# A change to a kernel

A Trainium2 kernel in raw Bass. Each change is traced through the code before it is run; then its result is given, and at the end why.

## The inputs

From the reference program:

~~~python
kernel_name = 'mk_lm_tower_d1_tok_ids1024_r4_3a3f6a'
~~~

The reference program's inputs, by name, type and shape:

~~~text
x: int32 [4, 512]
L0_tok_W: float32 [50257, 256]
L0_attn_Wq: float32 [256, 256]
L0_attn_bq: float32 [256]
L0_attn_Wk: float32 [256, 256]
L0_attn_bk: float32 [256]
L0_attn_Wv: float32 [256, 256]
L0_attn_bv: float32 [256]
L0_attn_Wo: float32 [256, 256]
L0_attn_bo: float32 [256]
L0_ffn_W_qkv: float32 [256, 768]
L0_ffn_b_qkv: float32 [768]
L0_ffn_W_gate: float32 [256, 8]
L0_ffn_b_gate: float32 [8]
L0_ffn_W_experts: float32 [8, 256, 256]
L0_ffn_b_experts: float32 [8, 256]
~~~

## The kernel

This version passes the check below. Parts that the changes do not touch are left out, as marked.

~~~python
from contextlib import ExitStack
import numpy as np
import concourse.bass as bass
from concourse import mybir
F32 = mybir.dt.float32
BF16 = mybir.dt.bfloat16
I32 = mybir.dt.int32
U32 = mybir.dt.uint32
ALU = mybir.AluOpType
ACT = mybir.ActivationFunctionType
AX = mybir.AxisListType
P = 128
B = 4
T = 512
NT = T // P
D = 256
NC = D // P
H = 16
HD = D // H
G = 4
GH = H // G
E = 8
TOP_K = 2
PARTS = 3
K_OF_Q = (3, 2, 1)
NB = sum(K_OF_Q)
SHIFT_ROW = NB * HD
KROWS = SHIFT_ROW + 2
VW = 32
VSTRIDE = 20
VCOLS = (H - 1) * VSTRIDE + VW
# ... lines 32 to 36 left out
LOCAL, FULL = 0, 1
LEAD = (7, 6)
TILES = (2, 4)
MAXIMA = (3, 4)
# ... lines 41 to 69 stand in the diff
TILE_JOBS = EXPERT_TILES // 2
BLOCKS = 2 * NT * 2
# ... lines 72 to 76 left out
def at(b, per_batch, k):
    return b * per_batch + k
def summed_before(per_stage):
    return [sum(per_stage[STAGES[i][0]] for i in range(s)) for s in range(len(STAGES) + 1)]
# ... lines 81 to 86 stand in the diff
        return (0, P) if w == 0 else (P, 3 * P)
    return (w % 2) * 2 * P, (w % 2 + 1) * 2 * P
def maxima_up_to(s, k):
    return MAXIMA_BEFORE[s] + (k + 1 if STAGES[s][0] == FULL else k + 1 + k // 2 + 1)
# ... lines 91 to 93 left out
def rows_beside(s, u):
    kind = STAGES[s][0]
# ... lines 96 to 100 left out
    after = STAGES[s + 1][0]
    first, end = (-(-TILES[after] * LEAD[after] * (head - H + j) // LEAD[kind]) for j in (0, 1))
# ... lines 103 to 119 left out
def output_turned(s, u):
    kind = STAGES[s][0]
    if u == 1 and s > 0:
        return G * s - 1
# ... lines 124 to 138 stand in the diff
            jobs += [("eb", b, j) for j in range(2) if step == EB_STEP[j]]
    if what == "out":
        jobs += [("ao", b, c) for c in range(NC) if step == AO_STEP[c]]
        jobs += [("wo", b, j) for j in range(2) if step == WO_STEP[j]]
# ... lines 143 to 148 left out
def half_slot_jobs(s, t):
    if s > START and t < 0:
        s, t = s - 1, HALF_SLOTS + t
        if s == START:
            return []
    jobs = [("shift", 0, 0)] if s == START and t == START_SHIFT else []
    if s > START:
        if t % 2 == shift_half(s, t // 2) and shift_turned(s, t // 2) is not None:
            jobs.append(("shift", shift_turned(s, t // 2), 0))
        if t % 2 == 1 and output_turned(s, t // 2) is not None:
            jobs.append(("o", output_turned(s, t // 2), 0))
    for what, b, first in PREPS[s]:
        jobs += prep_jobs(what, b, t - first)
    return [job for job in jobs if job[0] not in READ_LATER] + [job for job in jobs if job[0] in READ_LATER]
# ... lines 163 to 169 stand in the diff
def tower(nc, x, tok_w, wq, bq, wk, bk, wv, bv, wo, bo, wqkv, bqkv, wg, bg, wexp, bexp, out):
    with ExitStack() as ctx:
        def sb(name, shape, dt=F32):
            return ctx.enter_context(nc.sbuf_tensor(name, shape, dt))
        def sem(name):
            return ctx.enter_context(nc.semaphore(name))
# ... lines 176 to 181 left out
        AOT = xT_local
        w_q = sb("w_q", [P, NC, D])
# ... lines 184 to 191 stand in the diff
        ys = [sb(f"ys{k}", [P, 2, D]) for k in range(Y_RING)]
        qk_bias = [sb(f"qk_bias{k}", [P, 2, NC]) for k in (0, 1)]
        v_bias = [sb(f"v_bias{k}", [P, D]) for k in (0, 1)]
        o_bias = sb("o_bias", [P, D])
        gate_bias = sb("gate_bias", [P, E])
# ... lines 197 to 199 left out
        QS = [sb(f"QS{k}", [P, H, T], BF16) for k in (0, 1)]
        KS = [sb(f"KS{k}", [P, H, T], BF16) for k in (0, 1)]
        VS = [sb(f"VS{k}", [P, NT, VCOLS]) for k in range(3)]
        prob = sb("prob", [P, 2, GH, T])
        prob_local = prob[:, :, :, :].rearrange("p s i (a w) -> p s a i w", a=2)
        OT = sb("OT", [P, T])
        AO = sb("AO", [P, NT, D])
# ... lines 207 to 225 left out
        logit = sb("logit", [P, NT, E])
        neg_top = sb("neg_top", [P, NT])
        gexp = sb("gexp", [P, NT, E])
        gden = sb("gden", [P, NT])
        grec = sb("grec", [P, NT])
        above = sb("above", [P, NT, E, E])
        equal = sb("equal", [P, NT, E, E])
        combT = sb("combT", [E, T])
        before = sb("before", [P, E, E])
        rank = sb("rank", [P, NT, E])
# ... lines 236 to 239 left out
        picked = sb("picked", [P, PAIR_TILES, TOP_K, E])
        weight = [sb(f"weight{k}", [P, PAIR_TILES, TOP_K]) for k in (0, 1)]
# ... lines 242 to 245 left out
        tile_no = sb("tile_no", [P, EXPERT_TILES])
        tile_slot = sb("tile_slot", [P, EXPERT_TILES])
        row_no = sb("row_no", [P, 1])
        over = sb("over", [P, E, BLOCKS])
        blocks = sb("blocks", [P, E])
        earlier = sb("earlier", [P, E, E])
        base = sb("base", [P, E])
        position = sb("position", [P, PAIR_TILES, E])
        slot_f = sb("slot_f", [P, PAIR_TILES, TOP_K])
        slots = [sb(f"slots{k}", [P, PAIR_TILES, TOP_K], I32) for k in (0, 1)]
        ends = sb("ends", [P, E])
        ended = sb("ended", [P, EXPERT_TILES, E])
        tile_expert = sb("tile_expert", [P, EXPERT_TILES])
        tile_row = sb("tile_row", [P, EXPERT_TILES])
        w_rows = sb("w_rows", [P, EXPERT_TILES], I32)
        SC = [ctx.enter_context(nc.psum_tensor(f"SC{i}", [P, T], F32)) for i in (0, 1)]
        ST = [ctx.enter_context(nc.psum_tensor(f"ST{i}", [P, T], F32)) for i in range(3)]
        OB = ctx.enter_context(nc.psum_tensor("OB", [P, T], F32))
# ... lines 264 to 270 left out
        s_w2 = sem("other_weights_loaded")
# ... lines 272 to 281 left out
        s_xT = sem("xT")
# ... lines 283 to 287 left out
        s_v_ps = sem("v_in_psum")
        s_v = sem("v")
# ... lines 290 to 306 left out
        s_hb = sem("bo_added")
        s_ao_ps = sem("AO_turned")
# ... lines 309 to 315 stand in the diff
        s_comb_ps = sem("comb_turned")
        s_combT = sem("combT")
# ... lines 318 to 320 left out
        s_no = sem("numbers_as_floats")
# ... lines 322 to 342 left out
        def bank_of(job):
            return R[JOB[job] % 2]
        def xT_of(p):
            return xT_local if STAGES[p][0] == LOCAL else xT_full
# ... lines 347 to 354 left out
        def _(sp):
            sp.dma_start(ids[:, :], x).then_inc(s_ids, 16)
            for dst, src in ((w_q, wq), (w_k, wk), (w_v, wv)):
                sp.dma_start(dst[:, :, :], src.rearrange("(c p) n -> p c n", p=P)).then_inc(s_w, 16)
            for j, src in enumerate((bq, bk)):
                for c in range(NC):
                    sp.dma_start(qk_bias[LOCAL][:, j, c:c + 1], src[c * P:(c + 1) * P].unsqueeze(1)).then_inc(s_w, 16)
            for dst, src in ((v_bias[LOCAL], bv), (o_bias, bo)):
# ... lines 363 to 370 stand in the diff
                        .then_inc(s_w2, 16)
            sp.dma_start(v_bias[FULL][:, :], bqkv[2 * D:3 * D].rearrange("(a n) -> a n", a=1).to_broadcast([P, D]))\
                .then_inc(s_w2, 16)
            sp.dma_start(gate_bias[:, :], bg.rearrange("(a n) -> a n", a=1).to_broadcast([P, E])).then_inc(s_w2, 16)
            sp.dma_start(exp_bias[:, :], bexp).then_inc(s_w2, 16)
# ... lines 376 to 381 left out
            def stack(p, m, a, of_k, written):
# ... lines 383 to 386 left out
                heads, n = slice(8 * m, 8 * (m + 1)), K_OF_Q[a]
# ... lines 388 to 399 left out
            def write_out(b):
                sp.wait_ge(s_yadd, at(b, G, G))
                sp.wait_ge(s_moe, at(b, 2 * NT, 2 * NT))
                sp.dma_start(out_v[b], h[:, b * NT:(b + 1) * NT, :]).then_inc(s_out, 16)
# ... lines 404 to 412 stand in the diff
                        if step == LOAD_STEP + 2 * i:
                            load_sorted(b, i)
                        if step == STORE_STEP + 2 * i:
                            store_outputs(b, i)
            def zero_sorted(j):
                sp.dma_start(x_sorted[j * P:(j + 1) * P, :], ys[0][:, 0, :]).then_inc(s_filled, 16)
            def load_sorted(q, i):
                n = at(q, TILE_JOBS, i)
                if i == 0:
                    for b in (2 * q, 2 * q + 1):
                        sp.wait_ge(s_sorted[b], 16 * NT * TOP_K)
                if n >= X_RING:
                    sp.wait_ge(s_xs_ps, n - X_RING + 1)
# ... lines 426 to 428 left out
            def store_outputs(q, i):
                n = at(q, TILE_JOBS, i)
# ... lines 431 to 443 stand in the diff
                kind, b = STAGES[s]
                for u in range(UNITS):
                    if shift_turned(s, u) is not None:
                        shift_rows(shift_turned(s, u))
                    if s < LAST and STACK_SLOT <= u < STACK_SLOT + 2 * STACK_PIECES:
                        piece = u - STACK_SLOT
                        sp.wait_ge(s_st_ps, SCORES_BEFORE[s] + BANKS[kind] * u + 1)
# ... lines 451 to 468 left out
        def _(pool):
# ... lines 470 to 503 left out
            def sort_rows(q, n):
# ... lines 505 to 510 left out
                pool.indirect_dma_start(
                    x_sorted, bass.IndirectOffsetOnAxis(ap=slots[q][:, b % 2 * NT + t, k:k + 1].bitcast(U32), axis=0),
                    xn_of(STAGE[FULL, b])[:, t, :], None).then_inc(s_sorted[b], 16)
            def gather_weights(q, j):
                n = at(q, EXPERT_TILES, j)
                if j == 0:
# ... lines 517 to 523 stand in the diff
                    w_exp[n % W_RING][:, :, :].rearrange("p c n -> p (c n)"), None,
                    wexp.rearrange("e (p c) n -> (e p) (c n)", c=NC),
                    bass.IndirectOffsetOnAxis(ap=w_rows[:, j:j + 1].bitcast(U32), axis=0),
                ).then_inc(s_w_exp[n % W_RING], 16)
            def gather_outputs(b, t):
                q, n = b // 2, b * NT + t
# ... lines 530 to 537 stand in the diff
                    for k in range(Y_RING):
# ... lines 539 to 565 left out
            def add_attention(b, g):
# ... lines 567 to 572 left out
                pool.tensor_tensor(rows, rows, AF[:, :, columns], ALU.add).then_inc(s_yadd, 1)
            def prep(what, b, step):
                if what in ("local", "full"):
                    p = STAGE[(LOCAL, FULL)[what == "full"], b]
# ... lines 577 to 585 stand in the diff
                        if step == SCATTER_STEP + n // SCATTERS[b]:
                            sort_rows(b, n)
                if what == "experts":
                    for j in range(EXPERT_TILES):
                        if step == W_STEP + j:
# ... lines 591 to 597 stand in the diff
                    gather(2)
# ... lines 599 to 621 left out
        def _(act):
# ... lines 623 to 632 left out
            def copy_x(p, c):
                kind, b = STAGES[p]
# ... lines 635 to 642 stand in the diff
                    act.wait_ge(s_qk_ps, at(p, 4, 0))
                act.copy(xT_of(p)[:, c, :], bank_of(("x", p, c))[:, :]).then_inc(s_xT, 1)
            def copy_AO(b, c):
                act.wait_ge(s_ao_ps, at(b, NC, c + 1))
                if b in (0, 2):
                    act.wait_ge(s_qk_ps, at(STAGE[LOCAL, b // 2 + 2], 4, 4))
# ... lines 649 to 686 left out
            def prep(what, b, step):
                if what in ("local", "full"):
                    p = STAGE[(LOCAL, FULL)[what == "full"], b]
                    for c in range(NC):
# ... lines 691 to 703 stand in the diff
                        if b > 0:
                            act.wait_ge(s_eb_ps, at(b, 2, 0))
                        act.copy(combT[:, :], bank_of(("comb", b, 0))[0:E, :]).then_inc(s_combT, 1)
# ... lines 707 to 710 left out
                if what == "experts":
                    for i in range(TILE_JOBS):
                        if step == 2 * i:
                            copy_sorted(b, i)
# ... lines 715 to 721 stand in the diff
                    prep(what, b, t - first)
            act.wait_ge(s_w2, 16 * OTHER_LOADS)
# ... lines 724 to 744 left out
        def _(dve):
# ... lines 746 to 775 left out
            def leave_rest(p, i):
# ... lines 777 to 780 left out
                dve.scalar_tensor_tensor(out=rest[:, i % 2, :], in0=bank_of(("q", p, i))[:, :],
                                         scalar=qk_bias[kind][:, i % 2, i // 2:i // 2 + 1],
                                         in1=parts[:, i, 0, :], op0=ALU.add, op1=ALU.subtract)\
# ... lines 784 to 797 stand in the diff
                head, i = k // n, k % n
                r = ROWS_BEFORE[s] + k
                own_max, bank = neg_max[s % 2], SC[r % 2]
                dve.wait_ge(s_sc_ps, r + 1)
                if kind == FULL:
                    dve.tensor_reduce(own_max[:, i, head:head + 1], bank[:, :], AX.X, ALU.max,
                                      negate=True).then_inc(s_max, 1)
                elif i == 0:
                    for w in (0, 1):
                        first, last = window_columns(w)
                        dve.tensor_reduce(own_max[:, w, head:head + 1], bank[:, first:last], AX.X, ALU.max,
                                          negate=True).then_inc(s_max, 1)
# ... lines 810 to 844 left out
            def add_projected(b, j):
# ... lines 846 to 848 left out
                dve.tensor_tensor(rows, bank_of(("wo", b, j))[:, :].rearrange("p (t n) -> p t n", t=2), rows,
                                  ALU.add).then_inc(s_h2, 1)
            def gate_step(b, ins, k):
# ... lines 852 to 885 stand in the diff
                    q, tiles = b // 2, slice(b % 2 * NT, (b % 2 + 1) * NT)
                    dve.wait_ge(s_comb, b + 1)
                    if q > 0:
                        dve.wait_ge(s_route_ps, q)
# ... lines 890 to 936 stand in the diff
                dve.tensor_tensor(rows, bank_of(("eb", b, j))[:, :].rearrange("p (t n) -> p t n", t=2), rows,
                                  ALU.add).then_inc(s_yb, 1)
            def keep_outputs(q, i):
                n = at(q, TILE_JOBS, i)
                dve.wait_ge(s_ex_ps, n + 1)
                if n == 0:
                    dve.wait_ge(s_filled, 16 * EXPERT_TILES)
# ... lines 944 to 960 left out
            def prep(what, b, step):
                if what in ("local", "full"):
# ... lines 963 to 967 left out
                        mean_var(p)
# ... lines 969 to 979 stand in the diff
                    for j in range(2):
                        if what == "full" and step == EB_STEP[j]:
# ... lines 982 to 1007 left out
                set_ones(k)
# ... lines 1009 to 1015 stand in the diff
                for u in range(UNITS):
# ... lines 1017 to 1026 left out
        def _(pe):
            def claim(job):
                n = JOB[job]
                if n >= 2:
                    name, of, i = JOBS[n - 2]
                    if name == "shift":
                        pe.wait_ge(s_shT, of + 1)
                    if name == "o":
                        pe.wait_ge(s_norm, of + 1)
                    if name == "x":
                        pe.wait_ge(s_xT, at(of, NC, i + 1))
# ... lines 1038 to 1050 stand in the diff
                        pe.wait_ge(s_yb, at(of, 2, i + 1))
                    if name == "route":
                        pe.wait_ge(s_route, routed(of, 5))
                    if name == "xs":
                        pe.wait_ge(s_xsT, at(of, TILE_JOBS, i + 1))
                    if name == "ex":
                        pe.wait_ge(s_ys, at(of, TILE_JOBS, i + 1))
                return bank_of(job)
# ... lines 1059 to 1061 left out
            def turn_x(p, c):
                bank = claim(("x", p, c))
                for t in range(NT):
                    pe.wait_ge(s_xn, at(p, NT, t + 1))
                    mm = pe.transpose(bank[:, t * P:(t + 1) * P], xn_of(p)[:, t, c * P:(c + 1) * P], ident[:, :])
                mm.then_inc(s_x_ps, 1)
            def project_qk(p, i, between):
                kind = STAGES[p][0]
                bank = claim(("q", p, i))
                pe.wait_ge(s_xT, at(p, NC, NC))
                j, m = i % 2, i // 2
                for c in range(NC):
                    w = (w_q, w_k)[j][:, c, m * P:(m + 1) * P] if kind == LOCAL else \
                        w_qkv[:, c, j * D + m * P:j * D + (m + 1) * P]
                    if c == 1:
                        between()
                    mm = pe.matmul(bank[:, :], w, xT_of(p)[:, c, :], start=(c == 0), stop=(c == NC - 1))
                mm.then_inc(s_qk_ps, 1)
# ... lines 1080 to 1102 stand in the diff
                for t in range(NT):
                    mm = pe.transpose(bank[0:E, t * P:(t + 1) * P], comb[b % 2][:, t, :], ident[:, :])
                mm.then_inc(s_comb_ps, 1)
            def expert_bias(b, j):
                bank = claim(("eb", b, j))
                pe.wait_ge(s_combT, b + 1)
                for t in (2 * j, 2 * j + 1):
                    mm = pe.matmul(bank[:, (t % 2) * D:(t % 2 + 1) * D], combT[:, t * P:(t + 1) * P], exp_bias[:, :],
                                   start=True, stop=True)
                mm.then_inc(s_eb_ps, 1)
            def turn_AO(b, c):
                bank = claim(("ao", b, c))
                pe.wait_ge(s_norm, G * STAGE[LOCAL, b] + 2 * (c + 1))
                for t in range(NT):
                    mm = pe.transpose(bank[:, t * P:(t + 1) * P], AO[:, t, c * P:(c + 1) * P], ident[:, :])
# ... lines 1118 to 1165 left out
            def turn_shift(group):
                turned = claim(("shift", group, 0))[:, :].bitcast(BF16)
                pe.wait_ge(s_sh, group + 1)
                for t in range(NT):
                    mm = pe.transpose(turned[0:2 * GH, t * P:(t + 1) * P], shift[:, t, :], ident_bf[:, :])
                mm.then_inc(s_shT_ps, 1)
            def turn_O(group):
                bank = claim(("o", group, 0))
                pe.wait_ge(s_OT, group + 1)
                for t in range(NT):
                    mm = pe.transpose(bank[:, t * P:(t + 1) * P], OT[:, t * P:(t + 1) * P], ident[:, :])
                mm.then_inc(s_OT_ps, 1)
            def half_slot(s, t, rows):
                rows = list(rows)
# ... lines 1180 to 1186 stand in the diff
                        turn_O(of)
                    if name == "x":
                        turn_x(of, i)
                    if name == "q":
                        project_qk(of, i, between)
                    if name == "v":
                        project_v(of, i, between)
                    if name == "ao":
# ... lines 1195 to 1202 stand in the diff
                        expert_bias(of, i)
                    if name == "route":
                        count_rows(of)
# ... lines 1206 to 1232 left out
            def scores(s, u, e):
# ... lines 1234 to 1240 left out
                keys, bank, Q, K = slice(kt * P, (kt + 1) * P), ST[n % 3], QS[s % 2], KS[s % 2]
                if kind == FULL:
                    mm = pe.matmul(bank[:, :], K[0:KROWS, g * GH + e, keys], Q[0:KROWS, g * GH + e, :],
                                   start=True, stop=True)
                else:
                    w = 2 * P if kt < NT - 1 else P
                    for i in range(2):
                        head = g * GH + 2 * e + i
                        mm = pe.matmul(bank[:, i * 2 * P:i * 2 * P + w], K[0:KROWS, head, keys],
                                       Q[0:KROWS, head, kt * P:kt * P + w], start=(i == 0), stop=(i == 1),
                                       skip_group_check=True)
                mm.then_inc(s_st_ps, 1)
            def times_v(s, u):
                kind = STAGES[s][0]
                g, kt = u // NT, u % NT
                if kind == LOCAL:
# ... lines 1257 to 1264 stand in the diff
                columns = slice(0, T) if kind == FULL else slice(kt * P, kt * P + w)
                for i in range(GH):
                    p_of = prob[:, u % 2, i, :] if kind == FULL else prob_local[:, u % 2, u // 2 % 2, i, 0:w]
                    v = (g * GH + i) * VSTRIDE
                    mm = pe.matmul(OB[VW * i:VW * (i + 1), columns], VS[s % 3][:, kt, v:v + VW], p_of,
                                   start=(kt == 0), stop=(kt == NT - 1), skip_group_check=True)
                mm.then_inc(s_pv, 1)
            def slot(s, u):
# ... lines 1273 to 1288 left out
                if kind == LOCAL and u == UNITS - 1:
                    times_v(s, u - 1)
# ... lines 1291 to 1297 stand in the diff
            for s in range(len(STAGES)):
                for u in range(UNITS):
# ... lines 1300 to 1305 left out
def kernel(**inputs):
# ... lines 1307 to 1310 left out
    for name in _INS:
# ... lines 1312 to 1316 left out
        args.append(nc.dram_tensor(f"in_{name}", a.shape, mybir.dt.from_np(a.dtype), kind="ExternalInput").ap())
# ... lines 1318 to 1321 left out
~~~

## The check

Each version is built for the chip and then run in the instruction-level simulator with its race detector on. The run must end, and the outputs must be finite and agree with the reference within bounds. A version can fail by a data race, a semaphore race, a deadlock, NaN or inf, wrong values, a read of memory that it has not written, or a refusal by the build. The simulator fills memory that was never written with NaN and refuses most reads of bytes that still belong to an earlier tile. The race detector takes semaphore waits and drains, with what follows from them, as order. Queue order serves between TensorE's matmuls and transposes, except in the row-tile case below; on another engine it does not order a compute instruction's write after an earlier compute instruction's read, whatever the distance. It also counts as data races, when nothing orders them, two engines on one PSUM bank and 32-partition quadrant, reads included; two matmuls from different row tiles of one tiling mode into one bank and quadrant; and two Pool instructions in which different Q7 cores both read or both write the same 16 partitions, the cores being counted from each operand's start partition. A wait on an engine's compute instruction covers its earlier compute instructions. Most reads of SBUF or PSUM bytes last written under another tensor's name are refused, padding included.

## Change 1, to the kernel above

~~~diff
--- before.py
+++ after.py
@@ -41,29 +41,30 @@
 BANKS = (2, 4)
 PV_LAG = (2, 1)
 WARM = 11
-START_ROWS, START_SHIFT = 21, 27
+START_ROWS, START_SHIFT = 27, 32
 STAGES = ((LOCAL, 0), (LOCAL, 1), (LOCAL, 2), (FULL, 0), (LOCAL, 3), (FULL, 1), (FULL, 2), (FULL, 3))
 LAST = len(STAGES) - 1
 STAGE = {kb: s for s, kb in enumerate(STAGES)}
 START = -1
 PREPS = {
-    START: (("local", 0, 0), ("local", 1, 12)),
+    START: (("local", 0, 0), ("local", 1, 15)),
     0: (("local", 2, 1),),
     1: (("out", 0, 0), ("full", 0, 9)),
-    2: (("out", 1, 0), ("local", 3, 9)),
-    3: (("out", 2, 0), ("full", 1, 9), ("route", 0, 31)),
-    4: (("route", 0, -1), ("full", 2, 1), ("experts", 0, 25)),
-    5: (("experts", 0, -7), ("out", 3, 0), ("full", 3, 9), ("route", 1, 31)),
-    6: (("route", 1, -1), ("combine", 0, 10), ("combine", 1, 14), ("experts", 1, 15)),
-    7: (("experts", 1, -17), ("combine", 2, 12), ("combine", 3, 16)),
+    2: (("full", 0, -23), ("out", 1, 0), ("local", 3, 9)),
+    3: (("out", 2, 0), ("full", 1, 9)),
+    4: (("full", 1, -23), ("route", 0, 1), ("full", 2, 1), ("experts", 0, 25)),
+    5: (("experts", 0, -7), ("out", 3, 0), ("full", 3, 9)),
+    6: (("full", 3, -23), ("route", 1, 1), ("combine", 0, 10), ("combine", 1, 14), ("experts", 1, 17)),
+    7: (("experts", 1, -15), ("combine", 2, 14), ("combine", 3, 18)),
 }
+START_SLOTS = 36
 HALF_SLOTS = 2 * UNITS
 X_STEP = (6, 7)
-Q_STEP = (9, 11, 13, 15)
-V_STEP = (10, 12)
-GATE_STEP, COMB_STEP, EB_STEP = 8, 18, (19, 20)
+Q_STEPS = {"first": (9, 10, 11, 12), "later": (9, 11, 13, 15)}
+V_STEPS = {"first": (13, 14), LOCAL: (10, 12), FULL: (8, 8, 9, 10)}
+GATE_STEP, COMB_STEP, EB_STEP = 10, 22, (24, 26)
 AO_STEP, WO_STEP = (2, 6), (8, 9)
-GATE_STEPS = 13
+GATE_STEPS = 16
 READ_LATER = ("q", "ex", "o")
 PAIR_TILES = 2 * NT
 EXPERT_TILES = 2 * PAIR_TILES + E
@@ -81,6 +82,7 @@
 ROWS_BEFORE = summed_before([H * n for n in TILES])
 MAXIMA_BEFORE = summed_before([H * n for n in MAXIMA])
 SCORES_BEFORE = summed_before([UNITS * n for n in BANKS])
+V_BEFORE = summed_before([len(V_STEPS[kind]) for kind in (LOCAL, FULL)])
 MASKS_BEFORE = summed_before([UNITS, 0])
 def window_columns(w):
     if w < 2:
@@ -124,15 +126,17 @@
     if u % 4 == 2 - kind and u > 4:
         return G * s + u // 4 - 1
     return None
+def q_step(p):
+    return Q_STEPS["first" if p == 0 else "later"]
+def v_step(p):
+    return V_STEPS["first" if p == 0 else STAGES[p][0]]
 def prep_jobs(what, b, step):
     jobs = []
     if what in ("local", "full"):
         p = STAGE[(LOCAL, FULL)[what == "full"], b]
         jobs += [("x", p, c) for c in range(NC) if step == X_STEP[c]]
-        if what == "full" and step == GATE_STEP:
-            jobs.append(("gate", b, 0))
-        jobs += [("q", p, i) for i in range(4) if step == Q_STEP[i]]
-        jobs += [("v", p, j) for j in range(2) if step == V_STEP[j]]
+        jobs += [("q", p, i) for i in range(4) if step == q_step(p)[i]]
+        jobs += [("v", p, j) for j, first in enumerate(v_step(p)) if step == first]
         if what == "full" and step == COMB_STEP:
             jobs.append(("comb", b, 0))
         if what == "full":
@@ -163,7 +167,7 @@
 def all_jobs():
     jobs = []
     for s in range(START, len(STAGES)):
-        jobs += [job for t in range(HALF_SLOTS) for job in half_slot_jobs(s, t)]
+        jobs += [job for t in range(START_SLOTS if s == START else HALF_SLOTS) for job in half_slot_jobs(s, t)]
     return jobs + [("o", G * len(STAGES) - 1, 0)]
 JOBS = all_jobs()
 JOB = {job: n for n, job in enumerate(JOBS)}
@@ -184,8 +188,7 @@
         w_k = sb("w_k", [P, NC, D])
         w_v = sb("w_v", [P, NC, D])
         w_o = sb("w_o", [P, NC, D])
-        w_qkv = sb("w_qkv", [P, NC, 3 * D])
-        w_gate = sb("w_gate", [P, NC, E])
+        w_qkv = sb("w_qkv", [P, NC, 3 * D + E])
         w_exp = [w_q, w_k, w_v] + [sb(f"w_exp{k}", [P, NC, D]) for k in range(W_RING - 3)]
         xs = [sb(f"xs{k}", [P, 2, D]) for k in range(X_RING)]
         xsT = [sb(f"xsT{k}", [P, 2 * NC * P]) for k in (0, 1)]
@@ -309,7 +312,6 @@
         s_ao = sem("AOT")
         s_wo_ps = sem("projected")
         s_h2 = sem("h2")
-        s_gate_ps = sem("gate_in_psum")
         s_gs = sem("gate_steps")
         s_gexp = sem("gate_exp")
         s_comb = sem("comb")
@@ -363,8 +365,8 @@
                 sp.dma_start(dst[:, :], src.rearrange("(a n) -> a n", a=1).to_broadcast([P, D])).then_inc(s_w, 16)
             sp.wait_ge(s_rows[0], 16 * NT)
             sp.dma_start(w_o[:, :, :], wo.rearrange("(c p) n -> p c n", p=P)).then_inc(s_w2, 16)
-            sp.dma_start(w_qkv[:, :, :], wqkv.rearrange("(c p) n -> p c n", p=P)).then_inc(s_w2, 16)
-            sp.dma_start(w_gate[:, :, :], wg.rearrange("(c p) n -> p c n", p=P)).then_inc(s_w2, 16)
+            sp.dma_start(w_qkv[:, :, 0:3 * D], wqkv.rearrange("(c p) n -> p c n", p=P)).then_inc(s_w2, 16)
+            sp.dma_start(w_qkv[:, :, 3 * D:3 * D + E], wg.rearrange("(c p) n -> p c n", p=P)).then_inc(s_w2, 16)
             for j in range(2):
                 for c in range(NC):
                     sp.dma_start(qk_bias[FULL][:, j, c:c + 1], bqkv[j * D + c * P:j * D + (c + 1) * P].unsqueeze(1))\
@@ -404,9 +406,9 @@
             def prep(what, b, step):
                 if what in ("local", "full"):
                     p = STAGE[(LOCAL, FULL)[what == "full"], b]
-                    if step == Q_STEP[1] + 4:
+                    if step == q_step(p)[1] + 4:
                         write_parts(p, 0)
-                    if step == Q_STEP[3] + 4:
+                    if step == q_step(p)[3] + 4:
                         write_parts(p, 1)
                 if what == "experts":
                     for i in range(TILE_JOBS):
@@ -431,13 +433,13 @@
                 sp.wait_ge(s_ys, n + 1)
                 sp.dma_start(y_sorted[q][2 * i * P:2 * (i + 1) * P, :].rearrange("(j p) d -> p j d", p=P),
                              ys[n % Y_RING][:, :, :]).then_inc(s_stored[n % Y_RING], 16)
-            for t in range(HALF_SLOTS):
+            for t in range(START_SLOTS):
                 if t == START_SHIFT:
                     shift_rows(0)
                 for what, b, first in PREPS[START]:
                     prep(what, b, t - first)
                     for m in range(2):
-                        if b == 0 and t - first == Q_STEP[2 * m + 1] + 4:
+                        if b == 0 and t - first == q_step(0)[2 * m + 1] + 4:
                             for piece in range(STACK_PIECES):
                                 stack(0, m, piece // 2, piece % 2, 1)
             for s in range(len(STAGES)):
@@ -517,7 +519,7 @@
                     pool.wait_ge(s_route, routed(q, 13))
                 if n == 0:
                     pool.wait_ge(s_qk_ps, at(STAGE[LOCAL, B - 1], 4, 4))
-                    pool.wait_ge(s_v_ps, at(STAGE[LOCAL, B - 1], 2, 2))
+                    pool.wait_ge(s_v_ps, V_BEFORE[STAGE[LOCAL, B - 1] + 1])
                 if n >= W_RING:
                     pool.wait_ge(s_ex_ps, (n - W_RING) // 2 + 1)
                 pool.indirect_dma_start(
@@ -530,8 +532,7 @@
                 if n == 0:
                     p = STAGE[FULL, B - 1]
                     pool.wait_ge(s_wo_ps, at(B - 1, 2, 2))
-                    pool.wait_ge(s_gate_ps, B)
-                    pool.wait_ge(s_v_ps, at(p, 2, 2))
+                    pool.wait_ge(s_v_ps, V_BEFORE[p + 1])
                     pool.wait_ge(s_qk_ps, at(p, 4, 4))
                     pool.wait_ge(s_part2, at(p, 4, 4))
                 if b % 2 == 0 and t == 0:
@@ -577,9 +578,9 @@
                     if step == 1:
                         inv_std(p)
                     for i in range(4):
-                        if step == Q_STEP[i] + 3:
+                        if step == q_step(p)[i] + 3:
                             third_part(p, i)
-                    if what == "local" and step == Q_STEP[3] + 4:
+                    if what == "local" and step == q_step(p)[3] + 4:
                         add_bo(b)
                 if what == "route":
                     for n in range(PAIR_TILES * TOP_K):
@@ -591,7 +592,7 @@
                             gather_weights(b, j)
                 if what == "combine" and 0 <= step < NT:
                     gather_outputs(b, step)
-            for t in range(HALF_SLOTS):
+            for t in range(START_SLOTS):
                 if t == 2:
                     gather(1)
                 if t == 8:
@@ -635,8 +636,7 @@
                 act.wait_ge(s_x_ps, at(p, NC, c + 1))
                 if kind == FULL and b > 0:
                     act.wait_ge(s_qk_ps, at(STAGE[FULL, b - 1], 4, 4))
-                    act.wait_ge(s_v_ps, at(STAGE[FULL, b - 1], 2, 2))
-                    act.wait_ge(s_gate_ps, b)
+                    act.wait_ge(s_v_ps, V_BEFORE[STAGE[FULL, b - 1] + 1])
                 if kind == LOCAL and b == 3:
                     act.wait_ge(s_wo_ps, at(1, 2, 2))
                 elif kind == LOCAL and b > 0:
@@ -691,13 +691,13 @@
                         if step == X_STEP[c]:
                             copy_x(p, c)
                     if what == "full" and step == GATE_STEP + 1:
-                        act.wait_ge(s_gs, at(b, GATE_STEPS, 3))
+                        act.wait_ge(s_gs, at(b, GATE_STEPS, 6))
                         act.activation(gexp[:, :, :], logit[:, :, :], ACT.Exp).then_inc(s_gexp, 1)
                     for i in range(4):
-                        if step == Q_STEP[i] + 2:
+                        if step == q_step(p)[i] + 2:
                             second_part(p, i)
                     for i in range(4):
-                        if step == Q_STEP[i]:
+                        if step == q_step(p)[i]:
                             first_part(p, i)
                     if what == "full" and step == COMB_STEP:
                         act.wait_ge(s_comb_ps, b + 1)
@@ -715,7 +715,7 @@
             act.wait_ge(s_zero, 2)
             act.activation(first_exp[:, :], eps[:, :], ACT.Exp)
             act.wait_ge(s_w, 16 * QK_LOADS)
-            for t in range(HALF_SLOTS):
+            for t in range(START_SLOTS):
                 if t == START_SHIFT:
                     copy_shift(0)
                 for what, b, first in PREPS[START]:
@@ -784,14 +784,17 @@
                     .then_inc(s_rest, 1)
             def store_v(p, j):
                 kind = STAGES[p][0]
-                dve.wait_ge(s_v_ps, at(p, 2, j + 1))
+                dve.wait_ge(s_v_ps, V_BEFORE[p] + j + 1)
                 if p >= 3:
                     dve.wait_ge(s_pv, UNITS * (p - 2))
-                heads = VS[p % 3][:, 2 * j:2 * j + 2, 0:H * VSTRIDE].rearrange("p t (n v) -> p t n v", n=H)
+                bank, tiles = bank_of(("v", p, j)), 1 if kind == FULL else 2
+                heads = VS[p % 3][:, tiles * j:tiles * (j + 1), 0:H * VSTRIDE].rearrange("p t (n v) -> p t n v", n=H)
                 dve.tensor_tensor(heads[:, :, :, 0:HD],
-                                  bank_of(("v", p, j))[:, :].rearrange("p (t n d) -> p t n d", t=2, n=H),
+                                  bank[:, 0:tiles * D].rearrange("p (t n d) -> p t n d", t=tiles, n=H),
                                   v_bias[kind][:, :].rearrange("p (o n d) -> p o n d", o=1, n=H)
-                                  .to_broadcast([P, 2, H, HD]), ALU.add).then_inc(s_v, 1)
+                                  .to_broadcast([P, tiles, H, HD]), ALU.add).then_inc(s_v, 1)
+                if kind == FULL:
+                    dve.tensor_tensor(logit[:, j, :], bank[:, D:D + E], gate_bias[:, :], ALU.add).then_inc(s_gs, 1)
             def maxima(s, k):
                 kind = STAGES[s][0]
                 n = TILES[kind]
@@ -852,34 +855,31 @@
                 ins.then_inc(s_gs, 1)
                 dve.wait_ge(s_gs, at(b, GATE_STEPS, k))
             def gate_logits(b):
-                dve.wait_ge(s_gate_ps, b + 1)
-                gate_step(b, dve.tensor_tensor(
-                    logit[:, :, :], bank_of(("gate", b, 0))[:, 0:NT * E].rearrange("p (t e) -> p t e", t=NT),
-                    gate_bias[:, :].unsqueeze(1).to_broadcast([P, NT, E]), ALU.add), 1)
-                gate_step(b, dve.tensor_reduce(neg_top[:, :], logit[:, :, :], AX.X, ALU.max, negate=True), 2)
+                dve.wait_ge(s_gs, at(b, GATE_STEPS, NT))
+                gate_step(b, dve.tensor_reduce(neg_top[:, :], logit[:, :, :], AX.X, ALU.max, negate=True), 5)
                 gate_step(b, dve.tensor_tensor(logit[:, :, :], logit[:, :, :],
-                                               neg_top[:, :].unsqueeze(2).to_broadcast([P, NT, E]), ALU.add), 3)
+                                               neg_top[:, :].unsqueeze(2).to_broadcast([P, NT, E]), ALU.add), 6)
             def gate_weights(b, quarter):
                 by_e = gexp[:, :, :].unsqueeze(3).to_broadcast([P, NT, E, E])
                 by_j = gexp[:, :, :].unsqueeze(2).to_broadcast([P, NT, E, E])
                 if quarter == 0:
                     dve.wait_ge(s_gexp, b + 1)
-                    gate_step(b, dve.tensor_reduce(gden[:, :], gexp[:, :, :], AX.X, ALU.add), 4)
+                    gate_step(b, dve.tensor_reduce(gden[:, :], gexp[:, :, :], AX.X, ALU.add), 7)
                     dve.reciprocal(grec[:, :], gden[:, :])
                     dve.tensor_tensor(above[:, :, :, :], by_j, by_e, ALU.is_gt)
                 if quarter == 1:
-                    gate_step(b, dve.tensor_tensor(equal[:, :, :, :], by_j, by_e, ALU.is_equal), 5)
+                    gate_step(b, dve.tensor_tensor(equal[:, :, :, :], by_j, by_e, ALU.is_equal), 8)
                     gate_step(b, dve.tensor_tensor(equal[:, :, :, :], equal[:, :, :, :],
                                                    before[:, :, :].unsqueeze(1).to_broadcast([P, NT, E, E]),
-                                                   ALU.mult), 6)
+                                                   ALU.mult), 9)
                 if quarter == 2:
                     gate_step(b, dve.tensor_tensor(above[:, :, :, :], above[:, :, :, :], equal[:, :, :, :],
-                                                   ALU.add), 7)
-                    gate_step(b, dve.tensor_reduce(rank[:, :, :], above[:, :, :, :], AX.X, ALU.add), 8)
+                                                   ALU.add), 10)
+                    gate_step(b, dve.tensor_reduce(rank[:, :, :], above[:, :, :, :], AX.X, ALU.add), 11)
                 if quarter == 3:
                     gate_step(b, dve.scalar_tensor_tensor(out=chosen[:, :, :], in0=rank[:, :, :],
                                                           scalar=TOP_K - 0.5, in1=gexp[:, :, :], op0=ALU.is_lt,
-                                                          op1=ALU.mult), 9)
+                                                          op1=ALU.mult), 12)
                     dve.tensor_tensor(comb[b % 2][:, :, :], chosen[:, :, :],
                                       grec[:, :].unsqueeze(2).to_broadcast([P, NT, E]), ALU.mult).then_inc(s_comb, 1)
                 if quarter == 4:
@@ -890,47 +890,47 @@
                     dve.tensor_scalar(sel[:, tiles, :], rank[:, :, :], TOP_K - 0.5, None, ALU.is_lt).then_inc(s_sel, 1)
                     for k in range(TOP_K):
                         gate_step(b, dve.tensor_scalar(pick[:, tiles, k, :], rank[:, :, :], float(k), None,
-                                                       ALU.is_equal), 10 + k)
+                                                       ALU.is_equal), 13 + k)
                     gate_step(b, dve.tensor_tensor(picked[:, tiles, :, :], pick[:, tiles, :, :],
                                                    comb[b % 2][:, :, :].unsqueeze(2).to_broadcast([P, NT, TOP_K, E]),
-                                                   ALU.mult), 12)
-                    gate_step(b, dve.tensor_reduce(weight[q][:, tiles, :], picked[:, tiles, :, :], AX.X, ALU.add), 13)
+                                                   ALU.mult), 15)
+                    gate_step(b, dve.tensor_reduce(weight[q][:, tiles, :], picked[:, tiles, :, :], AX.X, ALU.add), 16)
             def route_step(q, ins, k):
                 ins.then_inc(s_route, 1)
                 dve.wait_ge(s_route, routed(q, k))
             def expert_blocks(q):
                 dve.wait_ge(s_route_ps, q + 1)
                 if q == 0:
-                    dve.wait_ge(s_no, 5)
+                    dve.wait_ge(s_no, 8)
                 cols = bank_of(("route", q, 0))[:, 0:(PAIR_TILES + 1) * E].rearrange("p (t e) -> p t e", e=E)
                 route_step(q, dve.tensor_tensor(
                     over[:, :, :], cols[:, PAIR_TILES, :].unsqueeze(2).to_broadcast([P, E, BLOCKS]),
                     tile_slot[:, 0:BLOCKS].unsqueeze(1).to_broadcast([P, E, BLOCKS]), ALU.is_gt), 1)
-                route_step(q, dve.tensor_reduce(blocks[:, :], over[:, :, :], AX.X, ALU.add), 2)
+                route_step(q, dve.tensor_reduce(blocks[:, :], over[:, :, :], AX.X, ALU.add), 5)
                 route_step(q, dve.tensor_tensor(earlier[:, :, :], before[:, :, :],
-                                                blocks[:, :].unsqueeze(1).to_broadcast([P, E, E]), ALU.mult), 3)
-                route_step(q, dve.tensor_reduce(base[:, :], earlier[:, :, :], AX.X, ALU.add), 4)
+                                                blocks[:, :].unsqueeze(1).to_broadcast([P, E, E]), ALU.mult), 6)
+                route_step(q, dve.tensor_reduce(base[:, :], earlier[:, :, :], AX.X, ALU.add), 7)
                 route_step(q, dve.scalar_tensor_tensor(
                     out=position[:, :, :], in0=base[:, :].unsqueeze(1).to_broadcast([P, PAIR_TILES, E]),
-                    scalar=float(P), in1=cols[:, 0:PAIR_TILES, :], op0=ALU.mult, op1=ALU.add), 5)
+                    scalar=float(P), in1=cols[:, 0:PAIR_TILES, :], op0=ALU.mult, op1=ALU.add), 8)
             def row_slots(q):
                 route_step(q, dve.tensor_tensor(
                     picked[:, :, :, :], pick[:, :, :, :],
-                    position[:, :, :].unsqueeze(2).to_broadcast([P, PAIR_TILES, TOP_K, E]), ALU.mult), 6)
-                route_step(q, dve.tensor_reduce(slot_f[:, :, :], picked[:, :, :, :], AX.X, ALU.add), 7)
-                route_step(q, dve.tensor_copy(slots[q][:, :, :], slot_f[:, :, :]), 8)
+                    position[:, :, :].unsqueeze(2).to_broadcast([P, PAIR_TILES, TOP_K, E]), ALU.mult), 9)
+                route_step(q, dve.tensor_reduce(slot_f[:, :, :], picked[:, :, :, :], AX.X, ALU.add), 10)
+                route_step(q, dve.tensor_copy(slots[q][:, :, :], slot_f[:, :, :]), 11)
             def tile_experts(q):
-                route_step(q, dve.tensor_tensor(ends[:, :], base[:, :], blocks[:, :], ALU.add), 9)
+                route_step(q, dve.tensor_tensor(ends[:, :], base[:, :], blocks[:, :], ALU.add), 12)
                 route_step(q, dve.tensor_tensor(
                     ended[:, :, :], ends[:, :].unsqueeze(1).to_broadcast([P, EXPERT_TILES, E]),
-                    tile_no[:, :].unsqueeze(2).to_broadcast([P, EXPERT_TILES, E]), ALU.is_le), 10)
-                route_step(q, dve.tensor_reduce(tile_expert[:, :], ended[:, :, :], AX.X, ALU.add), 11)
+                    tile_no[:, :].unsqueeze(2).to_broadcast([P, EXPERT_TILES, E]), ALU.is_le), 13)
+                route_step(q, dve.tensor_reduce(tile_expert[:, :], ended[:, :, :], AX.X, ALU.add), 14)
                 route_step(q, dve.tensor_scalar(tile_row[:, :], tile_expert[:, :], E - 1.0, float(P), ALU.min,
-                                                ALU.mult), 12)
+                                                ALU.mult), 15)
                 if q > 0:
                     for k in range(W_RING):
                         dve.wait_ge(s_w_exp[k], ring_count(q * EXPERT_TILES - W_RING + k, W_RING))
-                route_step(q, dve.tensor_scalar(w_rows[:, :], tile_row[:, :], row_no[:, 0:1], None, ALU.add), 13)
+                route_step(q, dve.tensor_scalar(w_rows[:, :], tile_row[:, :], row_no[:, 0:1], None, ALU.add), 16)
             def add_biases(b, j):
                 dve.wait_ge(s_eb_ps, at(b, 2, j + 1))
                 rows = h[:, b * NT + 2 * j:b * NT + 2 * j + 2, :]
@@ -969,11 +969,11 @@
                     if step in (3, 4):
                         norm_apply(p, 2 * (step - 3))
                         norm_apply(p, 2 * (step - 3) + 1)
+                    for j, first in enumerate(v_step(p)):
+                        if step == first:
+                            store_v(p, j)
                     if what == "full" and step == GATE_STEP:
                         gate_logits(b)
-                    for j in range(2):
-                        if step == V_STEP[j]:
-                            store_v(p, j)
                     for quarter in range(5):
                         if what == "full" and step == GATE_STEP + 3 + 2 * quarter:
                             gate_weights(b, quarter)
@@ -1009,7 +1009,7 @@
             for v in VS:
                 dve.memset(v[:, :, :], 1.0).then_inc(s_ones, 1)
             dve.wait_ge(s_ones, 5)
-            for t in range(HALF_SLOTS):
+            for t in range(START_SLOTS):
                 half_slot(START, t, first_rows(t))
             dve.wait_ge(s_w2, 16 * OTHER_LOADS)
             for s in range(len(STAGES)):
@@ -1038,13 +1038,13 @@
                     if name == "q":
                         pe.wait_ge(s_rest, at(of, 4, i + 1))
                     if name == "v":
-                        pe.wait_ge(s_v, at(of, 2, i + 1))
+                        pe.wait_ge(s_v, V_BEFORE[of] + i + 1)
+                        if STAGES[of][0] == FULL:
+                            pe.wait_ge(s_gs, at(STAGES[of][1], GATE_STEPS, i + 1))
                     if name == "ao":
                         pe.wait_ge(s_ao, at(of, NC, i + 1))
                     if name == "wo":
                         pe.wait_ge(s_h2, at(of, 2, i + 1))
-                    if name == "gate":
-                        pe.wait_ge(s_gs, at(of, GATE_STEPS, 1))
                     if name == "comb":
                         pe.wait_ge(s_combT, of + 1)
                     if name == "eb":
@@ -1080,23 +1080,17 @@
             def project_v(p, j, between):
                 kind = STAGES[p][0]
                 bank = claim(("v", p, j))
-                for t in (2 * j, 2 * j + 1):
+                if kind == FULL:
+                    pe.wait_ge(s_xT, at(p, NC, NC))
+                for t in (j,) if kind == FULL else (2 * j, 2 * j + 1):
                     if t == 2 * j + 1:
                         between()
                     for c in range(NC):
-                        w = w_v[:, c, :] if kind == LOCAL else w_qkv[:, c, 2 * D:3 * D]
-                        mm = pe.matmul(bank[:, (t % 2) * D:(t % 2 + 1) * D], xT_of(p)[:, c, t * P:(t + 1) * P], w,
+                        w = w_v[:, c, :] if kind == LOCAL else w_qkv[:, c, 2 * D:3 * D + E]
+                        first = t % 2 * D if kind == LOCAL else 0
+                        mm = pe.matmul(bank[:, first:first + w.shape[-1]], xT_of(p)[:, c, t * P:(t + 1) * P], w,
                                        start=(c == 0), stop=(c == NC - 1))
                 mm.then_inc(s_v_ps, 1)
-            def gate(b):
-                p = STAGE[FULL, b]
-                bank = claim(("gate", b, 0))
-                pe.wait_ge(s_xT, at(p, NC, NC))
-                for t in range(NT):
-                    for c in range(NC):
-                        mm = pe.matmul(bank[:, t * E:(t + 1) * E], xT_of(p)[:, c, t * P:(t + 1) * P], w_gate[:, c, :],
-                                       start=(c == 0), stop=(c == NC - 1))
-                mm.then_inc(s_gate_ps, 1)
             def turn_comb(b):
                 bank = claim(("comb", b, 0))
                 pe.wait_ge(s_comb, b + 1)
@@ -1180,7 +1174,9 @@
                 def between():
                     while rows:
                         row_scores(*rows.pop(0))
-                for name, of, i in half_slot_jobs(s, t):
+                for n, (name, of, i) in enumerate(half_slot_jobs(s, t)):
+                    if n == 2:
+                        between()
                     if name == "shift":
                         turn_shift(of)
                     if name == "o":
@@ -1195,8 +1191,6 @@
                         turn_AO(of, i)
                     if name == "wo":
                         project_out(of, i, between)
-                    if name == "gate":
-                        gate(of)
                     if name == "comb":
                         turn_comb(of)
                     if name == "eb":
@@ -1257,8 +1251,8 @@
                     pe.wait_ge(s_masked, MASKS_BEFORE[s] + u + 1)
                 else:
                     pe.wait_ge(s_prob, SCORES_BEFORE[s] + BANKS[FULL] * (u + 1))
-                if u in (0, 2):
-                    pe.wait_ge(s_v, at(s, 2, u // 2 + 1))
+                if kind == FULL and u < NT or u in (0, 2):
+                    pe.wait_ge(s_v, V_BEFORE[s] + (u if kind == FULL else u // 2) + 1)
                 if kt == 0 and G * s + g > 0:
                     pe.wait_ge(s_OT, G * s + g)
                 w = 2 * P if kt < NT - 1 else P
@@ -1291,7 +1285,7 @@
             pe.wait_ge(s_const, 4)
             pe.wait_ge(s_w, 16 * QK_LOADS)
             keep_warm(WARM)
-            for t in range(HALF_SLOTS):
+            for t in range(START_SLOTS):
                 half_slot(START, t, first_rows(t))
             pe.wait_ge(s_ones, 5)
             pe.wait_ge(s_w2, 16 * OTHER_LOADS)
~~~

### Trace

1. The hunks in order.
- Constants: START_ROWS/START_SHIFT 27/32, `START_SLOTS = 36`, new PREPS, Q_STEPS, V_STEPS, GATE_STEP 10, COMB_STEP 22, EB_STEP (24, 26), GATE_STEPS 16.
- V_BEFORE: running totals of v jobs (2 local, 4 full).
- prep_jobs/all_jobs: "gate" job removed, v jobs by kind, the start stage made 36 half slots long.
- Buffers: w_qkv grows to 3*D+E and w_gate goes.
- Semaphore s_gate_ps goes.
- SP: wg lands in w_qkv columns 768..775; write_parts and stack use q_step.
- Pool: waits on s_v_ps use V_BEFORE, the s_gate_ps wait is gone, loop bound START_SLOTS.
- ACT: the same waits; exp waits for gate step 6.
- DVE store_v: one tile per full job, plus a logit write with an s_gs increment.
- DVE gate steps renumbered 5..16; s_no wait 5 to 8; route steps renumbered 1, 5..16.
- DVE order: store_v before gate_logits.
- PE claim: "v" also waits on s_gs for full stages. project_v writes 264 columns, gate() is gone, `between()` runs at n == 2, times_v waits on V_BEFORE.

2. Matmul shape. Full: `w_qkv[:, c, 2 * D:3 * D + E]` has 256+8 = 264 columns, output `bank[:, 0:264]`, which is 1056 B of a 2 KiB bank. One group per bank, c=0 starts and c=1 stops. The two DMAs write 0:768 and 768:776; both increment s_w2, whose two loads existed before, so the number of loads stays the same. PE waits for `16 * OTHER_LOADS` after the start loop, and full stages are prepared only from stage 1 on. The operand is legal and written before it is read.

3. v counts. Stages are L L L F L F F F, so V_BEFORE = 0,2,4,6,10,12,16,20,24. store_v of p=3, j=0 waits 7; PE has by then made 6 local increments plus one. times_v for s=3 at u=0..3 waits s_v 7..10; for later u it has no v wait, and PE has already passed the fourth. For local s=4, u=0 waits 11 and u=2 waits 12. All agree. V_BEFORE[STAGE[LOCAL,3]+1] = 12 and V_BEFORE[8] = 24 are both reached.

4. Bank reuse after a full v job. Two DVE reads touch the bank: the add into VS (s_v) and the add into logit (s_gs). claim waits for s_v V_BEFORE[of]+i+1 and for s_gs at(b,16,i+1). Does s_gs reach 16b+i+1 only through this job's logit add? The order of increments on DVE is four logit adds, then steps 5..16, which is 16 per batch. Batches do not overlap on DVE as far as the prep windows show: full 0 ends before full 1, and full 2 starts at stage 4 slot 1. There, full 1's remaining gate work matters.

5. That case: full 1 starts at stage 3 slot 9. gate_weights quarters run at steps 13, 15, 17, 19, 21, so the last falls on slot 30 of stage 3. Steps 23 and up fall in stage 4 and hold only comb-side work (EB at 24 and 26). Full 2's first v is step 8, slot 9 of stage 4. So s_gs is exactly 32 by then. Full 3 behaves the same after full 2 (step 21 at slot 22 of stage 4). The counts hold.

6. Gate chain for b=0: four logit adds give s_gs 4. gate_logits waits 4, then the reduce gives 5, the add 6, exp waits 6, and the quarters give 7, 8, 9, 10, 11, 12. Quarter 4 gives 13, 14 (`13 + k`), then 15 and 16. Every number equals the count of increments. At step 10, store_v j=3 comes before gate_logits in the new order, so the wait for 4 closes on work already issued.

7. Logit reuse: the next batch's logit adds write what ACT's Exp read. DVE waited on `s_gexp, b + 1` in quarter 0, earlier in its own stream. Ordered.

8. The prep windows cross stages correctly: full 0 at first 9 in stage 1 covers steps up to 22, and -23 in stage 2 continues at 23. The same holds for full 1 (3 to 4) and full 3 (5 to 6). The comb job at step 22 is slot 31, the last of its stage, and eb at 24 is slot 1 of the next. Experts 1 at 17 in stage 6 reaches step 14, and -15 continues at 15.

9. Route chain. `route_step` does `ins.then_inc(s_route, 1)` and then `dve.wait_ge(s_route, routed(q, k))`. The old chain had 13 instructions numbered 1..13, one increment each. Does the new chain have three more instructions, as the gate chain does? expert_blocks still has over, blocks, earlier, base and position: five. row_slots has three, tile_experts five. Total 13, but the numbers are 1, 5, 6, ..., 16. No added instruction increments s_route in the diff.

10. By hand for q=0: `over` brings s_route to 1, the wait for routed(0,1) passes. `blocks` brings it to 2, and DVE then waits for routed(0, 5). The body of routed is in lines left out and unchanged. What it returns for 5 is the value PE's claim takes for `position` done, the fifth step, and what DVE waited for after its fifth increment. The third, fourth and fifth increments stand behind this wait in DVE's own stream. No printed line elsewhere increments s_route. Pool and PE only wait on it. DVE stops for ever.

11. Before that, `dve.wait_ge(s_no, 8)` replaces 5. The s_no increments ("numbers_as_floats") are in left-out, unchanged lines. If the total is below 8, the hang falls even earlier, at this line; if not, it falls at `blocks`. Either way it is on DVE in the route prep of stage 4.

12. Consequence: PE waits for VS and scores work by DVE. Everything behind DVE stops, and write_out(b) for the later batches never completes.

13. Other places that could fail earlier. Start stage: local 1 at 15, last q at step 15 is slot 30, third_part at 33 and write_parts at 34, inside 36; START_SHIFT 32 is also inside. Local 0 takes q at 9..12 and v at 13, 14; each claim waits for s_rest or s_v of two jobs earlier, on which DVE works without needing the later job. Calling `between()` at n == 2 only empties `rows` sooner; the later calls find it empty. The exact slots of leave_rest and first_rows are partly left out. No earlier fault shows.

14. Weighing: the v and gate merge is consistent, its riskiest access being the second DVE read of the v bank, closed by claim's s_gs wait. The route numbers are raised by three with no increments added, which is certain on every schedule and is met in stage 4. The forecast is a hang of DVE in expert_blocks for q=0.

Verdict before the run: it deadlocks (chance of passing: 3 in 100).

### Result

The version deadlocked.

~~~text
DeadlockException: Deadlock detected!
simulate(): machine quiescent with 13 timeline(s) still parked — deadlock:
  Core 0: DVE is stuck at I-3956 (TensorTensor, kernel.py:906): numbers_as_floats (Sem159) is 5 and must be >= 8. Everything found on this core that adds to it has run; PL I-948 (TensorScalarAffineSelect, kernel.py:504) is the last in program order.
  Core 0: SP is stuck at I-498 (DMACopy, kernel.py:399): shiftT (Sem136) is 17 and must be >= 18. ACT I-2306 (TensorCopy, kernel.py:663) would add 1, but comes 2 instructions after I-2303, where ACT is stuck; 14 more instructions would add to it.
  Core 0: PE is stuck at I-7042 (EventSemaphore, just before kernel.py:1170): route_steps (Sem163) is 
~~~

## Trying a fix

Step 11 found it: DVE's `numbers_as_floats` is 5 and must be >= 8, and every found adder has run. ACT's 2 instructions to go, `shiftT` at 17 of 18, follow. Behind it lies step 10's route renumbering. Both need their old counts; PE's line is cut.

~~~diff
--- before.py
+++ after.py
@@ -902,34 +902,34 @@
                 dve.wait_ge(s_route_ps, q + 1)
                 if q == 0:
-                    dve.wait_ge(s_no, 8)
+                    dve.wait_ge(s_no, 5)
                 cols = bank_of(("route", q, 0))[:, 0:(PAIR_TILES + 1) * E].rearrange("p (t e) -> p t e", e=E)
                 route_step(q, dve.tensor_tensor(
                     over[:, :, :], cols[:, PAIR_TILES, :].unsqueeze(2).to_broadcast([P, E, BLOCKS]),
                     tile_slot[:, 0:BLOCKS].unsqueeze(1).to_broadcast([P, E, BLOCKS]), ALU.is_gt), 1)
-                route_step(q, dve.tensor_reduce(blocks[:, :], over[:, :, :], AX.X, ALU.add), 5)
+                route_step(q, dve.tensor_reduce(blocks[:, :], over[:, :, :], AX.X, ALU.add), 2)
                 route_step(q, dve.tensor_tensor(earlier[:, :, :], before[:, :, :],
-                                                blocks[:, :].unsqueeze(1).to_broadcast([P, E, E]), ALU.mult), 6)
-                route_step(q, dve.tensor_reduce(base[:, :], earlier[:, :, :], AX.X, ALU.add), 7)
+                                                blocks[:, :].unsqueeze(1).to_broadcast([P, E, E]), ALU.mult), 3)
+                route_step(q, dve.tensor_reduce(base[:, :], earlier[:, :, :], AX.X, ALU.add), 4)
                 route_step(q, dve.scalar_tensor_tensor(
                     out=position[:, :, :], in0=base[:, :].unsqueeze(1).to_broadcast([P, PAIR_TILES, E]),
-                    scalar=float(P), in1=cols[:, 0:PAIR_TILES, :], op0=ALU.mult, op1=ALU.add), 8)
+                    scalar=float(P), in1=cols[:, 0:PAIR_TILES, :], op0=ALU.mult, op1=ALU.add), 5)
             def row_slots(q):
                 route_step(q, dve.tensor_tensor(
                     picked[:, :, :, :], pick[:, :, :, :],
-                    position[:, :, :].unsqueeze(2).to_broadcast([P, PAIR_TILES, TOP_K, E]), ALU.mult), 9)
-                route_step(q, dve.tensor_reduce(slot_f[:, :, :], picked[:, :, :, :], AX.X, ALU.add), 10)
-                route_step(q, dve.tensor_copy(slots[q][:, :, :], slot_f[:, :, :]), 11)
+                    position[:, :, :].unsqueeze(2).to_broadcast([P, PAIR_TILES, TOP_K, E]), ALU.mult), 6)
+                route_step(q, dve.tensor_reduce(slot_f[:, :, :], picked[:, :, :, :], AX.X, ALU.add), 7)
+                route_step(q, dve.tensor_copy(slots[q][:, :, :], slot_f[:, :, :]), 8)
             def tile_experts(q):
-                route_step(q, dve.tensor_tensor(ends[:, :], base[:, :], blocks[:, :], ALU.add), 12)
+                route_step(q, dve.tensor_tensor(ends[:, :], base[:, :], blocks[:, :], ALU.add), 9)
                 route_step(q, dve.tensor_tensor(
                     ended[:, :, :], ends[:, :].unsqueeze(1).to_broadcast([P, EXPERT_TILES, E]),
-                    tile_no[:, :].unsqueeze(2).to_broadcast([P, EXPERT_TILES, E]), ALU.is_le), 13)
-                route_step(q, dve.tensor_reduce(tile_expert[:, :], ended[:, :, :], AX.X, ALU.add), 14)
+                    tile_no[:, :].unsqueeze(2).to_broadcast([P, EXPERT_TILES, E]), ALU.is_le), 10)
+                route_step(q, dve.tensor_reduce(tile_expert[:, :], ended[:, :, :], AX.X, ALU.add), 11)
                 route_step(q, dve.tensor_scalar(tile_row[:, :], tile_expert[:, :], E - 1.0, float(P), ALU.min,
-                                                ALU.mult), 15)
+                                                ALU.mult), 12)
                 if q > 0:
                     for k in range(W_RING):
                         dve.wait_ge(s_w_exp[k], ring_count(q * EXPERT_TILES - W_RING + k, W_RING))
-                route_step(q, dve.tensor_scalar(w_rows[:, :], tile_row[:, :], row_no[:, 0:1], None, ALU.add), 16)
+                route_step(q, dve.tensor_scalar(w_rows[:, :], tile_row[:, :], row_no[:, 0:1], None, ALU.add), 13)
             def add_biases(b, j):
                 dve.wait_ge(s_eb_ps, at(b, 2, j + 1))
~~~

`s_no` has reached 5, so DVE enters the route chain. Its waits 1 to 13 then match one increment each, as do `routed(of, 5)` in PE's claim and Pool's `routed(q, 13)`. The gate chain keeps its 16 real increments. No buffer grows. The remaining risk is a race or deadlock in the moved windows of stages 4 to 7, which the hang hid; their printed counts and bank waits agree, so a pass is likely. Chance of passing: 88 in 100.

The patched version passed the check.

The pass confirms that DVE's waits for `s_no` and along the whole route chain can be met; the patched version was not run on a chip. The patch cures the fault: it restores true counts, adds no order, and gives up nothing of the merged v and gate job or the moved windows. No run tested the route hunks without the `s_no` hunk. The code shows no further place to mend.

## Why change 1 failed

A wait above all the increments that can precede it never ends. The rule comes from the code and the message, and it holds for each semaphore by itself. Before the change the `s_no` wait and every wait of the route chain equalled its count of increments. Only the gate chain gained three. A chip would hang too; the Trainium skill's page "Debugging Trainium Hangs" lists unsatisfiable semaphore waits as a cause. The chip was not run.

The trace in hindsight. The forecast was right. Step 11 named the wait that stopped the run, as the first of two candidates; steps 9 and 10 found the route numbering that lies behind it. Some details are off, and none moves the verdict. Step 12 has PE waiting for VS and scores work by DVE, while the message shows PE at a wait on route_steps, the semaphore on which `claim` waits before it reuses a route job's bank. Step 12 also speaks only of the later batches' `write_out`: `PREPS` places the first "combine" in stage 6, and the stop is in stage 4, so no batch is written out. Step 13 says each claim of local 0 waits for s_rest or s_v, but the first two q jobs come two jobs after the x jobs, so their claims wait for s_xT. Step 11 left the total of `s_no` open because its increments are left out, and the message settles it. Step 10 rested on the left-out body of `routed`, and its hang was not reached in the run. The patched version has neither fault. Step 13 left part of the start stage to left-out lines; the patched version keeps that schedule and passed.

To carry over. When steps are added to one numbered chain and its waits are renumbered, recount the increments of every semaphore whose wait number changed, including neighbouring chains and constants that gained no instruction.
